# Two conditional residual linear layers with masked weights and low-rank update

A Trainium2 kernel in raw Bass, and a series of changes to it. Each change is traced through the code, then its result is given.

Here KT = 8, HT = 4, XG = 4 and PAIR = 2. For each batch the Vector engine forms layer-0 weight sums as mask times a coefficient plus w0 in a ring of six slots, after Pool has added the identity to the entries that hold diagonal blocks; with coeff_neg added, the Scalar engine writes their high part and Vector the low part. The Tensor engine multiplies high and low parts with the x pairs into PSUM banks, and Scalar and Vector turn the sums into a high and low y. Layer 1 adds a low-rank term and runs as plain block products for batches 0 and 1, and from batch FIRST on as a Winograd scheme on the combined weights T1 to T4. Counting semaphores order the engines: every wait names a running total, so the order of the calls on a queue decides what a count means.

## The inputs

The reference program's inputs, by name, type and shape:

~~~text
x: float32 [8, 256, 1024]
condB_coeff: float32 [8]
itok_B_0_23: int32 [8]
mask_Bx4096x4096_ik1: int32 [8, 1024, 1024]
L0_cond_W: float32 [1024, 1024]
L0_cond_b: float32 [1024]
L1_cond_W: float32 [1024, 1024]
L1_cond_b: float32 [1024]
L1_cond_lora_As: float32 [32, 1024, 16]
L1_cond_lora_Bs: float32 [32, 16, 1024]
~~~

## The kernel

This version passes the check below. Parts that the changes do not touch are left out, as marked.

~~~python
from contextlib import ExitStack
import concourse.bass as bass
from concourse import mybir
ALU = mybir.AluOpType
ACT = mybir.ActivationFunctionType
F32 = mybir.dt.float32
F32R = mybir.dt.float32r
I32 = mybir.dt.int32
P = 128
BANK = 512
RING = 6
SCALING = 2.0
def cond_residual_two_layers(nc, x, cols, slot_ids, mask, w0, w1, b1, lora_a, lora_b, out):
    NB, XG, _, PAIR, T = x.shape
    KT = XG * PAIR
    D = KT * P
    SLOTS, _, _, R = lora_a.shape
    ST = T // P
    HALF = D // 2
    HT = KT // 2
    HALVED = 4
    FIRST = 2
    B_HI, B_ALL = 6 * R, 7 * R
# ... lines 24 to 27 left out
    Y_ORDER = (Y11, S3, V12, Y22, S1, S2, S4)
    W11, W12, W21, W22, T1, T2, T4 = range(7)
    T3 = W12
    T_SUMS = [(T1, k) for k in range(HT)] + [(T3, 0), (T2, 0), (T3, 1), (T2, 1), (T4, 0), (T4, 1)]
    T_ORDER = [(t, c) for t in (T1, T3, T4, T2) for c in range(2)]
    with ExitStack() as ctx:
        def sb(name, shape, dt):
            return ctx.enter_context(nc.sbuf_tensor(name, shape, dt))
        def sem(name):
            return ctx.enter_context(nc.semaphore(name))
# ... lines 38 to 73 left out
        banks = [ctx.enter_context(nc.psum_tensor(f"bank{j}", [P, BANK], F32)) for j in range(8)]
        SETS = ((5, 6, 7, 0), (1, 2, 3, 4))
# ... lines 76 to 122 left out
        y_hi_done = sem("y_hi_done")
        y_lo_done = sem("y_lo_done")
        h_full = sem("h_full")
        h_hi_done = sem("h_hi_done")
        h_lo_done = sem("h_lo_done")
        w12_read = sem("w12_read")
        p_full = sem("p_full")
        p_copied = sem("p_copied")
        p_added = sem("p_added")
        z_full = sem("z_full")
        z_done = sem("z_done")
        z_added = sem("z_added")
        out_v = out.rearrange("b (s p) n -> b s p n", p=P)
        w1_u = w1.rearrange("k p o -> p k o")
        def pair(b, u):
            return (u + PAIR) % XG if b == 0 and u < HT else u % HT
        def slot(buf, e):
            return buf[:, e % RING, :].rearrange("p (k o) -> p k o", k=PAIR)
        def entry(b, k):
            return KT * b + k
        def has_diagonal(b, k):
            return pair(b, k) // PAIR == k // HT
        def diagonals(b, k, h=1):
            if b == 0 and k < HALVED:
                return PAIR * (k - PAIR) + h + 1
            return PAIR + HT * b + (k + 1 if k < PAIR else k + 1 - HT)
        def need(eng, s, n):
            if n > 0:
                eng.wait_ge(s, n)
        def mask_landed(eng, e):
            eng.wait_ge(ring_in[e % RING], 16 * (e // RING + 1))
        def w0_landed(eng, e):
            eng.wait_ge(w0_in[e % RING], 16 * (e // RING + 1))
        def parts(b, k, h=1):
            return 2 * k + h + 1 if b == 0 and k < HALVED else KT * b + k + HALVED + 1
        def first_bank(o):
            return banks[SETS[1][o % HT]][:, 0:T]
        def layer0_bank(b, o):
            return banks[SETS[(b + o // HT) % 2][o % HT]]
        def layer1_bank(b, i):
            return banks[SETS[b % 2][i]]
        def h_bank(b):
            return banks[SETS[1][3] if b == 0 else SETS[(b + 1) % 2][0]]
        def by_rows(ap):
            return ap.rearrange("p (s t) -> p s t", s=ST)
        def y_count(b, o):
            return KT * b + o + 1
# ... lines 170 to 176 left out
        def winograd(b):
            return b >= FIRST
        def y_rows(o):
            return slice(Y11, Y21 + 1) if o < HT else slice(Y12, Y22 + 1)
        def y_parts(b, n):
            if winograd(b):
                return KT + XG * (FIRST - 1) + len(Y_ORDER) * (b - FIRST) + Y_ORDER.index(n) + 1
            return n + 1 if b == 0 else KT + XG * (b - 1) + n // PAIR + 1
        def s_count(b, n):
            return 4 * (b - FIRST) + (S3, S1, S2, S4).index(n) + 1
        def t_sums(t, i):
            return T_SUMS.index((t, i)) + 1
        def t_count(t, c):
            return T_ORDER.index((t, c)) + 1
        def t_raw(t):
            return w1_raw[0][:, T4] if t == T3 else w1_raw[1][:, t]
        def z_rows_of(b, i):
            return ((1, 1), (1, 0), (0, 0), (0, 1))[i] if winograd(b) else (i // 2, i % 2)
        def z_piece(b, i):
            s, n = z_rows_of(b, i)
            return z_rows[:, s, n * HALF:(n + 1) * HALF]
        def z_place(b, i):
            return (2, 1, 0, 3).index(i) + 1 if winograd(b) else i + 1
        def z_read(eng, b, i):
            if winograd(b):
                eng.wait_ge(z_added, 4 * (b - FIRST) + z_place(b, i))
            else:
                eng.wait_ge(z_done, 4 * b + z_place(b, i))
        X, V, W, Y = range(4)
# ... lines 206 to 223 left out
            def load_w1(k):
                j = PAIR * (k // HT)
                sp.dma_start(w1_raw[1][:, j:j + PAIR, k % HT, :],
                             w1[k].rearrange("p (n o) -> p n o", n=PAIR)).then_inc(w1_in[k], 16)
            def load_quarter(t, c, n, s):
                sp.dma_start(w1_raw[1][:, t, PAIR * c:PAIR * (c + 1), :],
                             w1_u[:, HT + PAIR * c:HT + PAIR * (c + 1), n * HALF:(n + 1) * HALF]).then_inc(s, 16)
            def load_x(b, g):
                if b > 0:
                    block_read(sp, b - 1, KT - 1)
                sp.dma_start(x_raw[:, g], x[b, g]).then_inc(x_in[g], 16)
# ... lines 235 to 273 left out
        def _(pool):
# ... lines 275 to 281 left out
            pool.tensor_scalar(coeff_neg[:], coeff_all, -1.0, None, ALU.mult).then_inc(coeff_done, 1)
            def w0_diagonal(b, k):
                e = entry(b, k)
                for i in range(PAIR):
                    if b == 0 and k < HALVED and i == 0:
                        pool.wait_ge(w0_first[k], 16)
                    else:
                        w0_landed(pool, e)
                    at = (PAIR * pair(b, k) + i) % HT * P
                    blk = slot(w0_at, e)[:, i, at:at + P]
                    ins = pool.tensor_tensor(blk, blk, ident[:], ALU.add)
                    if b == 0 and k < HALVED or i == PAIR - 1:
                        ins.then_inc(w0_diag, 1)
            def w1_diagonal(k):
                pool.wait_ge(w1_in[k], 16)
                blk = w1_raw[1][:, W11 if k < HT else W22, k % HT, (k % HT) * P:(k % HT + 1) * P]
                pool.tensor_tensor(blk, blk, ident[:], ALU.add).then_inc(w1_diag, 1)
            def lora_a_diff(b):
                pool.wait_ge(a_in, 16 * (b + 1))
                need(pool, a_lo_done, b)
                pool.tensor_tensor(a_raw[:, KT:KT + HT, :], a_raw[:, HT:KT, :], a_raw[:, 0:HT, :],
                                   ALU.subtract).then_inc(a_diff_done, 1)
            def lora_a_low(b):
                pool.wait_ge(a_hi_done, b + 1)
                pool.tensor_tensor(a_parts[:, :, 1, :], a_raw[:], a_parts[:, :, 0, :].bitcast(F32),
                                   ALU.subtract).then_inc(a_lo_done, 1)
            def lora_b_low(b, n):
                if n == 0:
                    pool.wait_ge(a_lo_done, b + 1)
                pool.wait_ge(b_tmp_done, 2 * b + n + 1)
                cols = slice(n * HALF, (n + 1) * HALF)
                pool.tensor_tensor(b_stack[B_HI:B_ALL, cols], b_raw[B_HI:B_ALL, cols],
                                   b_tmp[B_HI:B_ALL, :].bitcast(F32), ALU.subtract).then_inc(b_lo_done, 1)
            w0_diagonal(0, PAIR)
            w0_diagonal(0, PAIR + 1)
            for k in range(HT):
                w1_diagonal(k)
# ... lines 319 to 327 left out
            pool.dma_start(b_stack[B_ALL + 1:B_ALL + 2, :], b1_parts[:, 1, :]).then_inc(b1_done, 16)
            w0_diagonal(0, KT - 2)
            w0_diagonal(0, KT - 1)
            lora_a_diff(0)
            for k in range(HT, KT):
                w1_diagonal(k)
            lora_a_low(0)
            lora_b_low(0, 0)
            pool.wait_ge(b_lo_done, 1)
            w0_diagonal(1, 0)
            w0_diagonal(1, 1)
            pool.wait_ge(w0_diag, diagonals(1, 1))
            lora_b_low(0, 1)
            for b in range(1, NB):
                pool.wait_ge(b_lo_done, 2 * b)
                w0_diagonal(b, KT - 2)
                w0_diagonal(b, KT - 1)
                if b + 1 < NB:
                    w0_diagonal(b + 1, 0)
                    w0_diagonal(b + 1, 1)
                lora_a_diff(b)
                lora_a_low(b)
                lora_b_low(b, 0)
                lora_b_low(b, 1)
        @block.tensor
        def _(pe):
            def warm_up(n):
                for _ in range(n):
                    pe.transpose(banks[SETS[0][0]][:, 0:P], ident[:], ident[:])
            def first_high(u, i, o):
                w = slot(wc_hi, entry(0, u))[:, i, (o % HT) * P:(o % HT + 1) * P]
                for n in range(2):
                    pe.matmul(first_bank(o), w, x_two[:, pair(0, u), n, i, :], start=(u % HT == 0 and i == 0 and n == 0), stop=False,
                              skip_group_check=True)
            def first_low(u, i, o):
                last = u % HT == HT - 1 and i == PAIR - 1
                w = slot(wc_lo, entry(0, u))[:, i, (o % HT) * P:(o % HT + 1) * P]
                ins = pe.matmul(first_bank(o), w, x_two[:, pair(0, u), 0, i, :], start=False, stop=last, skip_group_check=True)
                if last:
                    ins.then_inc(y_full, 1)
                return ins
            def layer0_first(h):
                outs = range(HT * h, HT * (h + 1))
                if h == 1:
                    pe.wait_ge(y_lo_done, y_parts(0, HT - 1))
                for u in outs:
                    pe.wait_ge(x_lo_done, u % HT + 1)
                    for n, blocks in enumerate([[i] for i in range(PAIR)] if u < HALVED or u % HT == HT - 1 else [range(PAIR)]):
                        pe.wait_ge(wc_hi_done, parts(0, u, n) if u < HALVED else parts(0, u))
                        for part in [[o] for o in outs] if u % HT == HT - 1 and blocks[0] == PAIR - 1 else [outs]:
                            for i in blocks:
                                for o in part:
                                    first_high(u, i, o)
                            pe.wait_ge(wc_lo_done, parts(0, u, n) if u < HALVED else parts(0, u))
                            for i in blocks:
                                for o in part:
                                    ins = first_low(u, i, o)
                    if u % HT < HT - 1:
                        ins.then_inc(block_used, 1)
            def bank_free(b, o):
                i = o % HT
                if o >= HT:
                    z_read(pe, b - 1, i)
                elif b == 1:
                    pe.wait_ge(y_lo_done, y_parts(0, HT + i))
                    if i == 3:
                        pe.wait_ge(h_lo_done, 1)
                else:
                    pe.wait_ge(y_sum_done, KT * (b - 2) + HT + i + 1)
                    if i == 0:
                        pe.wait_ge(h_lo_done, b)
            def unit_high(b, u, k, o):
                if k == 0:
                    bank_free(b, o)
                w = slot(wc_hi, entry(b, u))[:, k % PAIR, (o % HT) * P:(o % HT + 1) * P]
                pe.matmul(layer0_bank(b, o)[:, 0:2 * T], w, x_two[:, k // PAIR, :, k % PAIR, :], start=(k == 0), stop=False,
                          skip_group_check=True)
            def unit_low(b, u, k, o):
                w = slot(wc_lo, entry(b, u))[:, k % PAIR, (o % HT) * P:(o % HT + 1) * P]
                ins = pe.matmul(layer0_bank(b, o)[:, 0:T], w, x_two[:, k // PAIR, 0, k % PAIR, :], start=False, stop=(k == KT - 1),
                                skip_group_check=True)
                if k == KT - 1:
                    ins.then_inc(y_full, 1)
                return ins
            def layer0_units(b, units):
                h = units[0] // HT
                outs = range(HT * h, HT * (h + 1))
                for u in units:
                    pe.wait_ge(x_lo_done, XG * b + u % HT + 1)
                    pe.wait_ge(wc_hi_done, parts(b, u))
                    for k in range(PAIR * (u % HT), PAIR * (u % HT + 1)):
                        for o in outs:
                            unit_high(b, u, k, o)
                for u in units:
                    pe.wait_ge(wc_lo_done, parts(b, u))
                    ks = range(PAIR * (u % HT), PAIR * (u % HT + 1))
                    if u % HT < HT - 1:
                        for k in ks:
                            for o in outs:
                                ins = unit_low(b, u, k, o)
                        ins.then_inc(block_used, 1)
                    else:
                        for o in outs:
                            for k in ks:
                                unit_low(b, u, k, o)
            def layer0_half(b, h):
                if b > FIRST:
                    n = HT if h == 1 else PAIR
                    for u in range(HT * h, HT * (h + 1), n):
                        layer0_units(b, range(u, u + n))
                    return
                for u in range(HT * h, HT * (h + 1)):
                    pe.wait_ge(x_lo_done, XG * b + u % HT + 1)
                    pe.wait_ge(wc_hi_done, parts(b, u))
                    for k in range(PAIR * (u % HT), PAIR * (u % HT + 1)):
                        outs = range(HT * h, HT * (h + 1))
                        for part in [[o] for o in outs] if k == KT - 1 else [outs]:
# ... lines 445 to 447 left out
                            for o in part:
                                ins = unit_low(b, u, k, o)
                    if u % HT < HT - 1:
                        ins.then_inc(block_used, 1)
            def product(bank, q, j, k, start):
                for n, (yp, wp) in enumerate(((0, 0), (0, 1), (1, 0))):
                    ins = pe.matmul(bank[:], y_two[:, q, k, yp, :], w1_two[wp][:, j, k, :],
                                    start=(start and k == 0 and n == 0), stop=False, skip_group_check=True)
                return ins
            def plain(b, i, k):
                s, n = z_rows_of(b, i)
                j = k // HT
                return product(layer1_bank(b, i), 2 * j + s, PAIR * j + n, k % HT, j == 0)
            def low_rank(hs, q, a, k, start):
                return pe.matmul(hs, a_parts[:, a, :, :], y_two[:, q, k, :, :], start=start, stop=False,
                                 skip_group_check=True)
            def plain_low_rank(b):
                pe.wait_ge(a_lo_done, b + 1)
                for k in range(KT):
                    ins = low_rank(h_bank(b)[0:2 * R, :], y_rows(k), k, k % HT, k == 0)
                ins.then_inc(h_full, 1)
            def winograd_low_rank(b):
                pe.wait_ge(a_lo_done, b + 1)
# ... lines 471 to 475 left out
                for k in range(HT):
                    ins = low_rank(hs[:, 2 * P:4 * P], Y22, KT + k, k, False)
                ins.then_inc(h_full, 1)
            def close(b, i):
                pe.wait_ge(h_hi_done, 3 * (b + 1))
# ... lines 481 to 486 left out
                pe.matmul(layer1_bank(b, i)[:], h_stack[:, s * P:(s + 1) * P], b_stack[:, n * HALF:(n + 1) * HALF],
                          start=False, stop=True, skip_group_check=True).then_inc(z_full, 1)
            def all_banks(k, yp, wp):
                h = k // HT
# ... lines 491 to 495 left out
            def low_weights(k):
                pe.wait_ge(w1_lo_done, k + 1)
                all_banks(k, 0, 1)
# ... lines 499 to 512 left out
            def layer1_plain(b):
# ... lines 514 to 519 left out
                if b == FIRST - 1:
                    ins.then_inc(w12_read, 1)
                pe.wait_ge(y_lo_done, y_parts(b, KT - 1))
                plain_low_rank(b)
# ... lines 524 to 529 left out
            def layer1_winograd(b):
# ... lines 531 to 539 left out
                whole(X, Y11, W11, True).then_inc(p_full, 1)
                whole(V, S3, T3, True).then_inc(p_full, 1)
                whole(W, V12, W21, True)
                pe.wait_ge(p_copied, copied + 2)
# ... lines 544 to 548 left out
                pe.wait_ge(p_copied, copied + 1)
                whole(X, S2, T2, False).then_inc(p_full, 1)
                close(b, W)
                close(b, V)
                pe.wait_ge(y_lo_done, y_parts(b, S4))
                pe.wait_ge(p_added, b - FIRST + 1)
                for k in range(HT):
                    product(layer1_bank(b, Y), S4, W22, k, False)
# ... lines 557 to 575 left out
        def _(act):
            def weights_high(b, k):
                e = entry(b, k)
                for lo, hi in ((0, HALF), (HALF, D)) if b == 0 and k < HALVED else ((0, D),):
                    act.wait_ge(sum_done, parts(b, k, lo // HALF))
                    act.activation(wc_hi[:, e % RING, lo:hi], sums[:, e % RING, lo:hi], ACT.Identity,
                                   bias=coeff_neg[:, b:b + 1]).then_inc(wc_hi_done, 1)
            def w1_high(k):
                act.wait_ge(w1_in[k], 16)
                act.wait_ge(w1_diag, k + 1)
                j = PAIR * (k // HT)
                act.activation(w1_two[0][:, j:j + PAIR, k % HT, :], w1_raw[1][:, j:j + PAIR, k % HT, :],
                               ACT.Copy).then_inc(w1_hi_done, 1)
            def w12_copy(k):
                act.wait_ge(w1_in[k], 16)
                act.activation(t_raw(T3)[:, k, :], w1_raw[1][:, W12, k, :], ACT.Copy).then_inc(w12_copied, 1)
            def t_high(t, c):
                act.wait_ge(t_sum_done, t_sums(t, PAIR * c + 1 if t == T1 else c))
                if t == T3:
                    act.wait_ge(w12_read, 1)
                elif t == T4:
                    act.wait_ge(t_lo_done, t_count(T3, c))
                ks = slice(PAIR * c, PAIR * (c + 1))
                act.activation(w1_two[0][:, t, ks, :], t_raw(t)[:, ks, :], ACT.Copy).then_inc(t_hi_done, 1)
            def x_high(b, g):
                g = pair(b, g)
                act.wait_ge(x_in[g], 16 * (b + 1))
                act.activation(x_two[:, g, 0], x_raw[:, g], ACT.Copy).then_inc(x_hi_done, 1)
            def y_high_first(o):
                act.wait_ge(y_full, o + 1)
                act.activation(y_two[:, y_rows(o), o % HT, 0, :], by_rows(first_bank(o)), ACT.Identity,
                               bias=b0_cols[:, o:o + 1]).then_inc(y_hi_done, 1)
            def y_copy(b, o):
                act.wait_ge(y_full, y_count(b, o))
                act.activation(y_raw[:, y_rows(o), o % HT, 1, :], by_rows(layer0_bank(b, o)[:, T:2 * T]), ACT.Identity,
                               bias=b0_cols[:, o:o + 1]).then_inc(y_copied, 1)
            def y_high_pair(b, g):
                act.wait_ge(y_sum_done, KT * (b - 1) + PAIR * (g + 1))
                o = PAIR * g
                ks = slice(o % HT, o % HT + PAIR)
                act.activation(y_two[:, y_rows(o), ks, 0, :], y_raw[:, y_rows(o), ks, 1, :],
                               ACT.Copy).then_inc(y_hi_done, 1)
            def y_high(b, n):
                if n in (Y11, V12, Y22):
                    act.wait_ge(y_sum_done, KT * (b - 1) + (HT if n == Y11 else KT))
                else:
                    act.wait_ge(s_done, s_count(b, n))
                at = S4 if n == V12 else S2 if n == S3 else n
                act.activation(y_two[:, n, :, 0, :], y_raw[:, at, :, 1, :], ACT.Copy).then_inc(y_hi_done, 1)
            def h_high(b):
                act.wait_ge(h_full, b + 1)
                hs = h_bank(b)[:].rearrange("p (s n t) -> p n s t", s=ST, n=2)
                for lo, hi, n in ((0, 2 * R, 0), (2 * R, 4 * R, 1), (B_HI, B_ALL, 0)):
                    act.activation(by_rows(h_stack[lo:hi, :]), hs[0:hi - lo, n], ACT.Copy,
                                   scale=SCALING).then_inc(h_hi_done, 1)
            def p_copy(b, n):
                i, to = ((X, W), (V, X), (X, Y))[n]
                act.wait_ge(p_full, 4 * (b - FIRST) + (1, 2, 4)[n])
                s, _ = z_rows_of(b, to)
                act.wait_ge(z_out[s], 16 * b)
                act.activation(z_piece(b, to), layer1_bank(b, i)[:], ACT.Copy).then_inc(p_copied, 1)
            def z_copy(b, i):
                act.wait_ge(z_full, 4 * b + z_place(b, i))
                s, _ = z_rows_of(b, i)
                need(act, z_out[s], 16 * b)
                act.activation(z_piece(b, i), layer1_bank(b, i)[:], ACT.Copy).then_inc(z_done, 1)
            def store(b, s, lo=0, hi=D):
                for i in range(4):
                    rows, n = z_rows_of(b, i)
                    if rows == s and lo <= n * HALF < hi:
                        z_read(act, b, i)
                act.dma_start(out_v[b, s][:, lo:hi], z_rows[:, s, lo:hi]).then_inc(z_out[s], 16)
            def lora_a_high(b):
                act.wait_ge(a_diff_done, b + 1)
                need(act, h_full, b)
                act.activation(a_parts[:, :, 0, :], a_raw[:], ACT.Copy).then_inc(a_hi_done, 1)
            def lora_b_high(b):
                act.wait_ge(b_in, 16 * (b + 1))
                act.activation(b_stack[0:B_HI, :], b_raw[0:B_HI, :], ACT.Copy).then_inc(b_hi_done, 1)
            def lora_b_copy(b, n):
                need(act, b_lo_done, 2 * b + n)
                act.activation(b_tmp[B_HI:B_ALL, :], b_raw[B_HI:B_ALL, n * HALF:(n + 1) * HALF],
                               ACT.Copy).then_inc(b_tmp_done, 1)
            act.dma_start(cols_all[:], cols).then_inc(cols_in, 16)
            act.dma_start(slot(mask_at, 0)[:, 0, :], mask[0, pair(0, 0), 0][:, 0, :]).then_inc(mask_first[0], 16)
            x_high(0, 0)
            act.wait_ge(fill_done, 2)
            act.activation(h_stack[B_HI:P, :], fill_ones[B_HI:P, :], ACT.Copy).then_inc(stacks_set, 1)
            act.activation(b_stack[B_HI:P, :], fill_zeros[B_HI:P, :], ACT.Copy).then_inc(stacks_set, 1)
            act.wait_ge(coeff_done, 2)
            weights_high(0, 0)
            x_high(0, 1)
            act.dma_start(ids[:], slot_ids).then_inc(ids_in, 16)
            act.dma_start(b1_raw[:], b1).then_inc(b1_in, 16)
            weights_high(0, 1)
            for u in range(2, HT):
                x_high(0, u)
                weights_high(0, u)
            act.wait_ge(cols_in, 16)
            w1_high(0)
            w12_copy(0)
            for o in range(HT):
                y_high_first(o)
            w1_high(1)
            w12_copy(1)
# ... lines 681 to 684 left out
            for u in range(HT, KT):
                weights_high(0, u)
            lora_a_high(0)
            w1_high(HT)
            lora_b_high(0)
            for o in range(HT, KT):
                y_high_first(o)
            lora_b_copy(0, 0)
            for k in range(HT + 1, KT):
                w1_high(k)
            lora_b_copy(0, 1)
            weights_high(1, 0)
            x_high(1, 0)
            x_high(1, 1)
            weights_high(1, 1)
            h_high(0)
            x_high(1, 2)
            x_high(1, 3)
            weights_high(1, 2)
            weights_high(1, 3)
            for i in range(4):
                z_copy(0, i)
            for u in range(HT, KT - 1):
                weights_high(1, u)
            store(0, 0)
            store(0, 1)
            t_high(T1, 0)
            for o in range(HT - 1):
                y_copy(1, o)
            weights_high(1, KT - 1)
            y_copy(1, HT - 1)
            y_high_pair(1, 0)
            y_high_pair(1, 1)
            t_high(T1, 1)
            lora_b_high(1)
            lora_b_copy(1, 0)
            lora_a_high(1)
            for o in range(HT, KT):
                y_copy(1, o)
            y_high_pair(1, 2)
            y_high_pair(1, 3)
            lora_b_copy(1, 1)
            weights_high(2, 0)
            weights_high(2, 1)
            h_high(1)
            weights_high(2, 2)
            weights_high(2, 3)
            for g in range(XG):
                x_high(2, g)
            t_high(T3, 0)
            z_copy(1, 0)
            t_high(T3, 1)
            for i in range(1, 4):
                z_copy(1, i)
            weights_high(2, 4)
            t_high(T4, 0)
            weights_high(2, 5)
            t_high(T4, 1)
            weights_high(2, KT - 2)
            store(1, 0)
            store(1, 1)
            y_copy(2, 0)
            y_copy(2, 1)
            weights_high(2, KT - 1)
            y_copy(2, 2)
            y_copy(2, 3)
            y_high(2, Y11)
            y_high(2, S3)
            t_high(T2, 0)
            t_high(T2, 1)
            lora_a_high(2)
            for o in range(HT, KT):
                y_copy(2, o)
            y_high(2, V12)
            y_high(2, Y22)
            lora_b_high(2)
            lora_b_copy(2, 0)
            p_copy(2, 0)
            y_high(2, S1)
            p_copy(2, 1)
            y_high(2, S2)
            y_high(2, S4)
            lora_b_copy(2, 1)
            def next_high(b):
                if b + 1 < NB:
                    weights_high(b + 1, 0)
                    weights_high(b + 1, 1)
                    if b == FIRST:
                        h_high(b)
                    x_high(b + 1, 0)
                    x_high(b + 1, 1)
                if b == FIRST:
                    p_copy(b, 2)
                else:
                    h_high(b)
                if b + 1 < NB:
                    weights_high(b + 1, PAIR)
                    x_high(b + 1, 2)
                    x_high(b + 1, 3)
                if b > FIRST:
                    p_copy(b, 2)
                if b + 1 < NB:
                    weights_high(b + 1, HT - 1)
                    weights_high(b + 1, HT)
                    weights_high(b + 1, HT + 1)
            next_high(FIRST)
            for b in range(FIRST + 1, NB):
                weights_high(b, KT - 2)
                store(b - 1, 0)
                store(b - 1, 1)
                for o in range(HT):
                    y_copy(b, o)
                weights_high(b, KT - 1)
                y_high(b, Y11)
                y_high(b, S3)
                lora_b_high(b)
                lora_b_copy(b, 0)
                lora_a_high(b)
                for o in range(HT, KT):
                    y_copy(b, o)
                y_high(b, V12)
                y_high(b, Y22)
                lora_b_copy(b, 1)
                p_copy(b, 0)
                y_high(b, S1)
                p_copy(b, 1)
                y_high(b, S2)
                y_high(b, S4)
# ... lines 813 to 819 left out
        def _(dve):
            def weights_sum(b, k, h=None):
                e = entry(b, k)
                lo, hi = (0, D) if h is None else (HALF * h, HALF * (h + 1))
                if h == 0:
                    dve.wait_ge(mask_first[k], 16)
                else:
                    mask_landed(dve, e)
                if has_diagonal(b, k):
                    dve.wait_ge(w0_diag, diagonals(b, k) if h is None else diagonals(b, k, h))
                elif h == 0:
                    dve.wait_ge(w0_first[k], 16)
                else:
                    w0_landed(dve, e)
                dve.scalar_tensor_tensor(out=sums[:, e % RING, lo:hi], in0=mask_at[:, e % RING, lo:hi],
                                         scalar=coeff_two[:, b:b + 1], in1=w0_at[:, e % RING, lo:hi],
                                         op0=ALU.mult, op1=ALU.add).then_inc(sum_done, 1)
            def weights_low(b, k, h=None):
                lo, hi = (0, D) if h is None else (HALF * h, HALF * (h + 1))
                n = parts(b, k) if h is None else parts(b, k, h)
                dve.wait_ge(wc_hi_done, n)
                dve.wait_ge(sum_done, n)
                e = entry(b, k)
                dve.scalar_tensor_tensor(out=wc_lo[:, e % RING, lo:hi], in0=sums[:, e % RING, lo:hi],
                                         scalar=coeff_neg[:, b:b + 1], in1=wc_hi[:, e % RING, lo:hi].bitcast(F32),
                                         op0=ALU.add, op1=ALU.subtract).then_inc(wc_lo_done, 1)
            def step(b, k):
                if k < KT - 1:
                    weights_sum(b, k + 1)
                weights_low(b, k)
            def w1_low(k):
                dve.wait_ge(w1_hi_done, k + 1)
                if k < HT:
                    dve.wait_ge(t_sum_done, t_sums(T1, k))
                    dve.wait_ge(w12_copied, k + 1)
                j = PAIR * (k // HT)
                dve.tensor_tensor(w1_two[1][:, j:j + PAIR, k % HT, :], w1_raw[1][:, j:j + PAIR, k % HT, :],
                                  w1_two[0][:, j:j + PAIR, k % HT, :].bitcast(F32),
                                  ALU.subtract).then_inc(w1_lo_done, 1)
            def w22_diagonal(c):
                dve.wait_ge(w22_in[c], 16)
                for k in range(PAIR * c, PAIR * (c + 1)):
                    blk = t_raw(T2)[:, k, k * P:(k + 1) * P]
                    ins = dve.tensor_tensor(blk, blk, ident[:], ALU.add)
                ins.then_inc(t_diag, 1)
            def t1_sum(k):
                dve.wait_ge(w1_in[k], 16)
                dve.wait_ge(w1_diag, k + 1)
                dve.tensor_tensor(t_raw(T1)[:, k, :], w1_raw[1][:, W12, k, :], w1_raw[1][:, W11, k, :],
                                  ALU.subtract).then_inc(t_sum_done, 1)
            def t_sum(t, c):
                ks = slice(PAIR * c, PAIR * (c + 1))
                if t == T3:
                    dve.wait_ge(t_diag, c + 1)
                    dve.wait_ge(w12_copied, PAIR * (c + 1))
                    p, q = t_raw(T2), t_raw(T3)
                elif t == T2:
                    dve.wait_ge(t_sum_done, t_sums(T3, c))
                    p, q = t_raw(T2), t_raw(T1)
                else:
                    dve.wait_ge(w21_in[c], 16)
                    dve.wait_ge(t_sum_done, t_sums(T2, c))
                    p, q = t_raw(T4), t_raw(T2)
                dve.tensor_tensor(t_raw(t)[:, ks, :], p[:, ks, :], q[:, ks, :], ALU.subtract).then_inc(t_sum_done, 1)
            def t_low(t, c):
                ks = slice(PAIR * c, PAIR * (c + 1))
                dve.wait_ge(t_hi_done, t_count(t, c))
                dve.tensor_tensor(w1_two[1][:, t, ks, :], t_raw(t)[:, ks, :],
                                  w1_two[0][:, t, ks, :].bitcast(F32), ALU.subtract).then_inc(t_lo_done, 1)
            def x_low(b, g):
                dve.wait_ge(x_hi_done, XG * b + g + 1)
                g = pair(b, g)
                dve.tensor_tensor(x_two[:, g, 1], x_raw[:, g], x_two[:, g, 0].bitcast(F32), ALU.subtract).then_inc(x_lo_done, 1)
            def y_low_first(o):
                dve.wait_ge(y_hi_done, o + 1)
                dve.scalar_tensor_tensor(out=y_two[:, y_rows(o), o % HT, 1, :], in0=by_rows(first_bank(o)),
                                         scalar=b0_cols[:, o:o + 1], in1=y_two[:, y_rows(o), o % HT, 0, :].bitcast(F32),
                                         op0=ALU.add, op1=ALU.subtract).then_inc(y_lo_done, 1)
            def y_sum(b, o):
                dve.wait_ge(y_copied, KT * (b - 1) + o + 1)
                ys = y_raw[:, y_rows(o), o % HT, 1, :]
                dve.tensor_tensor(ys, by_rows(layer0_bank(b, o)[:, 0:T]), ys, ALU.add).then_inc(y_sum_done, 1)
            def y_low_pair(b, g):
                dve.wait_ge(y_hi_done, y_parts(b, PAIR * g))
                o = PAIR * g
                ks = slice(o % HT, o % HT + PAIR)
                dve.tensor_tensor(y_two[:, y_rows(o), ks, 1, :], y_raw[:, y_rows(o), ks, 1, :],
                                  y_two[:, y_rows(o), ks, 0, :].bitcast(F32), ALU.subtract).then_inc(y_lo_done, 1)
            def y_add(b, n):
                def at(q):
                    return y_raw[:, q, :, 1, :]
# ... lines 911 to 925 left out
            def y_low(b, n):
                dve.wait_ge(y_hi_done, y_parts(b, n))
                at = S4 if n == V12 else S2 if n == S3 else n
                dve.tensor_tensor(y_two[:, n, :, 1, :], y_raw[:, at, :, 1, :],
                                  y_two[:, n, :, 0, :].bitcast(F32), ALU.subtract).then_inc(y_lo_done, 1)
            def h_low(b):
                dve.wait_ge(h_hi_done, 3 * (b + 1))
                hs = h_bank(b)[:].rearrange("p (s n t) -> p n s t", s=ST, n=2)
                dve.scalar_tensor_tensor(out=by_rows(h_stack[4 * R:6 * R, :]), in0=hs[0:2 * R, 0], scalar=SCALING,
                                         in1=by_rows(h_stack[0:2 * R, :]).bitcast(F32),
                                         op0=ALU.mult, op1=ALU.subtract).then_inc(h_lo_done, 1)
            def p_add(b):
                dve.wait_ge(p_full, 4 * (b - FIRST) + 3)
                dve.wait_ge(p_copied, 3 * (b - FIRST) + 2)
                to = z_piece(b, X)
                dve.tensor_tensor(to, layer1_bank(b, Y)[:], to, ALU.add).then_inc(p_added, 1)
            def z_add(b, i):
                dve.wait_ge(z_full, 4 * b + z_place(b, i))
                if i == X:
                    dve.wait_ge(p_added, b - FIRST + 1)
                else:
                    dve.wait_ge(p_copied, 3 * (b - FIRST) + (1 if i == W else 3))
                if i == V:
                    dve.wait_ge(z_out[1], 16 * b)
                of = z_piece(b, Y if i == V else i)
                dve.tensor_tensor(z_piece(b, i), layer1_bank(b, i)[:], of, ALU.add).then_inc(z_added, 1)
            dve.memset(fill_ones[B_HI:P, :], 1.0).then_inc(fill_done, 1)
            dve.memset(fill_zeros[B_HI:P, :], 0.0).then_inc(fill_done, 1)
            x_low(0, 0)
            dve.wait_ge(coeff_done, 2)
            weights_sum(0, 0, 0)
            weights_sum(0, 0, 1)
            weights_low(0, 0, 0)
            for u in range(1, HT):
                weights_low(0, u - 1, 1)
                weights_sum(0, u, 0)
                x_low(0, u)
                weights_sum(0, u, 1)
                weights_low(0, u, 0)
            weights_low(0, HT - 1, 1)
            dve.wait_ge(cols_in, 16)
            t1_sum(0)
            y_low_first(0)
            w1_low(0)
            y_low_first(1)
            t1_sum(1)
            w1_low(1)
# ... lines 973 to 975 left out
            w1_low(2)
            weights_sum(0, HT)
            for u in range(HT, KT):
                step(0, u)
            t1_sum(HT - 1)
            w1_low(HT - 1)
            y_low_first(HT)
            w1_low(HT)
            y_low_first(HT + 1)
            w1_low(HT + 1)
            y_low_first(HT + 2)
            y_low_first(HT + 3)
            weights_sum(1, 0)
            w1_low(HT + 2)
            weights_sum(1, 1)
            w1_low(HT + 3)
            x_low(1, 0)
            weights_low(1, 0)
            h_low(0)
            x_low(1, 1)
            weights_low(1, 1)
            weights_sum(1, 2)
            x_low(1, 2)
            x_low(1, 3)
            weights_sum(1, 3)
            weights_low(1, 2)
            step(1, 3)
            step(1, 4)
            step(1, 5)
            weights_low(1, 6)
            weights_sum(1, 7)
            y_sum(1, 0)
            y_sum(1, 1)
            weights_low(1, 7)
            y_sum(1, 2)
            y_sum(1, 3)
            y_low_pair(1, 0)
            y_low_pair(1, 1)
            w22_diagonal(0)
            t_sum(T3, 0)
            t_sum(T2, 0)
            t_low(T1, 0)
            w22_diagonal(1)
            t_sum(T3, 1)
            for o in range(HT, KT):
                y_sum(1, o)
            weights_sum(2, 0)
            y_low_pair(1, 2)
            y_low_pair(1, 3)
            weights_sum(2, 1)
            weights_low(2, 0)
            weights_sum(2, 2)
            weights_low(2, 1)
            h_low(1)
            t_sum(T2, 1)
            weights_sum(2, 3)
            weights_low(2, 2)
            t_low(T1, 1)
            for g in range(XG):
                x_low(2, g)
            weights_low(2, 3)
            t_sum(T4, 0)
            weights_sum(2, 4)
            t_sum(T4, 1)
            weights_low(2, 4)
            t_low(T3, 0)
            weights_sum(2, 5)
            t_low(T3, 1)
            weights_low(2, 5)
            t_low(T4, 0)
            weights_sum(2, KT - 2)
            t_low(T4, 1)
            weights_low(2, KT - 2)
            weights_sum(2, KT - 1)
            for o in range(HT):
                y_sum(2, o)
            weights_low(2, KT - 1)
            y_add(2, S3)
            y_low(2, Y11)
            y_low(2, S3)
            t_low(T2, 0)
            for o in range(HT, KT):
                y_sum(2, o)
            y_add(2, S1)
            y_low(2, V12)
            t_low(T2, 1)
            y_add(2, S2)
            y_low(2, Y22)
# ... lines 1064 to 1067 left out
            def next_low(b):
                if b + 1 < NB:
                    weights_sum(b + 1, 0)
                    step(b + 1, 0)
                    weights_low(b + 1, 1)
# ... lines 1073 to 1120 left out
def kernel(x, condB_coeff, itok_B_0_23, mask_Bx4096x4096_ik1, L0_cond_W, L0_cond_b, L1_cond_W, L1_cond_b,
# ... lines 1122 to 1127 left out
    NB, T, D = x.shape
    KT = D // P
    given = {"x": x.reshape(NB, T, KT // 2, 2, P).transpose(0, 2, 4, 3, 1),
# ... lines 1131 to 1134 left out
             "lora_a": la.reshape(la.shape[0], KT, P, la.shape[2]).transpose(0, 2, 1, 3), "lora_b": np.tile(np.asarray(L1_cond_lora_Bs), (1, 7, 1))}
    arrays, args = {}, []
    for name, a in given.items():
        a = np.ascontiguousarray(a)
        arrays[f"in_{name}"] = a
        args.append(nc.dram_tensor(f"in_{name}", a.shape, mybir.dt.from_np(a.dtype), kind="ExternalInput").ap())
    args.append(nc.dram_tensor("out", (NB, T, D), F32, kind="ExternalOutput").ap())
# ... lines 1142 to 1145 left out
~~~

## The check

Each version is built for the chip and then run in the instruction-level simulator with its race detector on. The run must end, and the outputs must be finite and agree with the reference within bounds. A version can fail by a data race (a PSUM bank conflict among them), a semaphore race, a deadlock, NaN or inf, wrong values, a read of memory that it has not written, or a refusal by the build. The simulator fills memory that was never written with NaN and refuses most reads of bytes that still belong to an earlier tile.

## Change 1, to the kernel above

~~~diff
--- before.py
+++ after.py
@@ -135,7 +135,7 @@
         out_v = out.rearrange("b (s p) n -> b s p n", p=P)
         w1_u = w1.rearrange("k p o -> p k o")
         def pair(b, u):
-            return (u + PAIR) % XG if b == 0 and u < HT else u % HT
+            return (u + PAIR) % XG if (u < HT if b == 0 else u >= HT) else u % HT
         def slot(buf, e):
             return buf[:, e % RING, :].rearrange("p (k o) -> p k o", k=PAIR)
         def entry(b, k):
@@ -145,7 +145,9 @@
         def diagonals(b, k, h=1):
             if b == 0 and k < HALVED:
                 return PAIR * (k - PAIR) + h + 1
-            return PAIR + HT * b + (k + 1 if k < PAIR else k + 1 - HT)
+            if b == 0:
+                return k + 1 - PAIR
+            return HT * b + (k + 1 if k < PAIR else k + 1 - PAIR)
         def need(eng, s, n):
             if n > 0:
                 eng.wait_ge(s, n)
@@ -340,8 +342,8 @@
             lora_b_low(0, 1)
             for b in range(1, NB):
                 pool.wait_ge(b_lo_done, 2 * b)
-                w0_diagonal(b, KT - 2)
-                w0_diagonal(b, KT - 1)
+                w0_diagonal(b, HT)
+                w0_diagonal(b, HT + 1)
                 if b + 1 < NB:
                     w0_diagonal(b + 1, 0)
                     w0_diagonal(b + 1, 1)
@@ -400,11 +402,11 @@
                 if k == 0:
                     bank_free(b, o)
                 w = slot(wc_hi, entry(b, u))[:, k % PAIR, (o % HT) * P:(o % HT + 1) * P]
-                pe.matmul(layer0_bank(b, o)[:, 0:2 * T], w, x_two[:, k // PAIR, :, k % PAIR, :], start=(k == 0), stop=False,
+                pe.matmul(layer0_bank(b, o)[:, 0:2 * T], w, x_two[:, pair(b, u), :, k % PAIR, :], start=(k == 0), stop=False,
                           skip_group_check=True)
             def unit_low(b, u, k, o):
                 w = slot(wc_lo, entry(b, u))[:, k % PAIR, (o % HT) * P:(o % HT + 1) * P]
-                ins = pe.matmul(layer0_bank(b, o)[:, 0:T], w, x_two[:, k // PAIR, 0, k % PAIR, :], start=False, stop=(k == KT - 1),
+                ins = pe.matmul(layer0_bank(b, o)[:, 0:T], w, x_two[:, pair(b, u), 0, k % PAIR, :], start=False, stop=(k == KT - 1),
                                 skip_group_check=True)
                 if k == KT - 1:
                     ins.then_inc(y_full, 1)
@@ -792,9 +794,9 @@
                 weights_high(b, KT - 2)
                 store(b - 1, 0)
                 store(b - 1, 1)
+                weights_high(b, KT - 1)
                 for o in range(HT):
                     y_copy(b, o)
-                weights_high(b, KT - 1)
                 y_high(b, Y11)
                 y_high(b, S3)
                 lora_b_high(b)
~~~

For batches after the first, the second-half layer-0 entries take their x pairs in rotated order, with diagonals, Pool's calls and the matmul slices rewritten, and weights_high(b, KT - 1) moves ahead of y_copy. Two things are to be checked: whether diagonals(b, k) equals the w0_diag total once that entry's w0_diagonal finishes, and whether weights_high(b, KT - 1) gets its sum_done without those y_copy calls.

Pool raises w0_diag once per row block in w0_diagonal(0, PAIR) and w0_diagonal(0, PAIR + 1), which gives 4, and once per call afterwards: (0, KT - 2) makes 5, (0, KT - 1) makes 6, (1, 0) makes 7. The new line `return HT * b + (k + 1 if k < PAIR else k + 1 - PAIR)` has no PAIR in front, so diagonals(1, 0) is 4 + 1 = 5.

has_diagonal(1, 0) holds, so weights_sum(1, 0) takes no w0_landed, and its w0_diag wait is its only guard against Pool's write in w0_at slot 8 % 6 = 2. It passes after w0_diagonal(0, KT - 2). w1_low(HT + 1), earlier on the Vector queue, proves Pool done through w1_diagonal(HT + 1), but two more w1_diagonal calls, lora_a_low(0) and lora_b_low(0, 0) stand before w0_diagonal(1, 0) adds ident into slot 2. Vector's read and Pool's write of that slot are unordered.

The moved weights_high(b, KT - 1) waits for weights_sum, whose body waits on ring landings and w0_diag, not on y_copied. Its loop begins at batch 3, so the batch-1 conflict is met first.

Verdict: it fails with a data race.

Result: the version failed with a data race.

~~~text
RaceCondition: Single-core race (core 0)
READ(ring_raw_53) without proper synchronization with prior op WRITE(ring_raw_53) which is Pool instruction #33, but this READ is only synchronized with Pool instructions through #28.
Prior Instruction I-563 :  PL TensorTensor wait:S[w0_in2]>=32 out=[dt.float32@ring_raw_53_set+2048:[[12288, 128], [1, 128]]] in=[dt.float32@ring_raw_53_set+2048:[[12288, 128], [1, 128]], dt.float32@ident_set:[[128, 128], [1, 128]]] op=AluOpType.add 
[cut]
~~~

## Change 2, to the kernel above

~~~diff
--- before.py
+++ after.py
@@ -135,7 +135,7 @@
         out_v = out.rearrange("b (s p) n -> b s p n", p=P)
         w1_u = w1.rearrange("k p o -> p k o")
         def pair(b, u):
-            return (u + PAIR) % XG if b == 0 and u < HT else u % HT
+            return (u + PAIR) % XG if (u < HT if b == 0 else u >= HT) else u % HT
         def slot(buf, e):
             return buf[:, e % RING, :].rearrange("p (k o) -> p k o", k=PAIR)
         def entry(b, k):
@@ -145,7 +145,7 @@
         def diagonals(b, k, h=1):
             if b == 0 and k < HALVED:
                 return PAIR * (k - PAIR) + h + 1
-            return PAIR + HT * b + (k + 1 if k < PAIR else k + 1 - HT)
+            return PAIR + HT * b + (k + 1 if k < PAIR else k + 1 - (HT if b == 0 else PAIR))
         def need(eng, s, n):
             if n > 0:
                 eng.wait_ge(s, n)
@@ -340,8 +340,8 @@
             lora_b_low(0, 1)
             for b in range(1, NB):
                 pool.wait_ge(b_lo_done, 2 * b)
-                w0_diagonal(b, KT - 2)
-                w0_diagonal(b, KT - 1)
+                w0_diagonal(b, HT)
+                w0_diagonal(b, HT + 1)
                 if b + 1 < NB:
                     w0_diagonal(b + 1, 0)
                     w0_diagonal(b + 1, 1)
@@ -400,11 +400,11 @@
                 if k == 0:
                     bank_free(b, o)
                 w = slot(wc_hi, entry(b, u))[:, k % PAIR, (o % HT) * P:(o % HT + 1) * P]
-                pe.matmul(layer0_bank(b, o)[:, 0:2 * T], w, x_two[:, k // PAIR, :, k % PAIR, :], start=(k == 0), stop=False,
+                pe.matmul(layer0_bank(b, o)[:, 0:2 * T], w, x_two[:, pair(b, u), :, k % PAIR, :], start=(k == 0), stop=False,
                           skip_group_check=True)
             def unit_low(b, u, k, o):
                 w = slot(wc_lo, entry(b, u))[:, k % PAIR, (o % HT) * P:(o % HT + 1) * P]
-                ins = pe.matmul(layer0_bank(b, o)[:, 0:T], w, x_two[:, k // PAIR, 0, k % PAIR, :], start=False, stop=(k == KT - 1),
+                ins = pe.matmul(layer0_bank(b, o)[:, 0:T], w, x_two[:, pair(b, u), 0, k % PAIR, :], start=False, stop=(k == KT - 1),
                                 skip_group_check=True)
                 if k == KT - 1:
                     ins.then_inc(y_full, 1)
~~~

For batches after the first, the second-half layer-0 entries take their x pairs in rotated order, and diagonals, Pool's w0_diagonal calls and the x_two slices in the matmuls follow pair. Two things are to be checked: whether the x_two pair read in unit_high and unit_low matches the weight rows in that ring slot, and whether diagonals(b, k) equals the w0_diag total after that entry's w0_diagonal.

From batch 1 on, pair(b, u) gives 2, 3, 0, 1 for u = 4 to 7. pair names a slot's weight rows: the first mask load reads `mask[0, pair(0, 0), 0]` into slot 0, and w0_diagonal places ident by `PAIR * pair(b, k) + i`. unit_high and unit_low now read `x_two[:, pair(b, u), ...]` with row block k % PAIR, so rows and x agree. k still runs 0 to 7 over the four entries, so start and stop keep their places. For u = 4 the x_lo_done wait names only the batch's first pair, but u = 3 of the first half, earlier on the same queue, has waited for XG * b + 4.

From batch 1 on, has_diagonal now holds for k = 0, 1, 4, 5. Pool reaches 6 in batch 0, then (1, 0) 7, (1, 1) 8, (1, HT) 9, (1, HT + 1) 10, (2, 0) 11. diagonals returns 5 and 6 for (0, 6) and (0, 7), then 7, 8, 2 + 4 + 3 = 9 and 10, and both sides grow by 4 per batch. w0_diagonal waits for its own entry to land, so the count also proves the landing.

Verdict: it passes the check.

Result: the version passed the check.

## Change 3, to the kernel above

~~~diff
--- before.py
+++ after.py
@@ -135,7 +135,7 @@
         out_v = out.rearrange("b (s p) n -> b s p n", p=P)
         w1_u = w1.rearrange("k p o -> p k o")
         def pair(b, u):
-            return (u + PAIR) % XG if b == 0 and u < HT else u % HT
+            return (u + PAIR) % XG if (u < HT if b == 0 else u >= HT) else u % HT
         def slot(buf, e):
             return buf[:, e % RING, :].rearrange("p (k o) -> p k o", k=PAIR)
         def entry(b, k):
@@ -145,7 +145,7 @@
         def diagonals(b, k, h=1):
             if b == 0 and k < HALVED:
                 return PAIR * (k - PAIR) + h + 1
-            return PAIR + HT * b + (k + 1 if k < PAIR else k + 1 - HT)
+            return PAIR + HT * b + (k + 1 if k < PAIR else k + 1 - (HT if b == 0 else PAIR))
         def need(eng, s, n):
             if n > 0:
                 eng.wait_ge(s, n)
~~~

The x pair order of second-half layer-0 entries is rotated for batches after the first by editing pair, and diagonals gets a matching offset. Two things are to be checked: whether Pool's w0_diagonal calls name exactly the entries for which has_diagonal is true, in the order diagonals counts, and whether the x_two pair that unit_high and unit_low read matches the weight rows in the slot.

From batch 1 on the new pair gives 2, 3, 0, 1 for k = 4 to 7. pair names a slot's weight rows: the first mask load reads `mask[0, pair(0, 0), 0]` into slot 0, and has_diagonal compares pair(b, k) // PAIR with k // HT. It now holds for k = 0, 1, 4, 5, and diagonals(1, 4) is 2 + 4 + 3 = 9. Pool still calls `w0_diagonal(b, KT - 2)` and `w0_diagonal(b, KT - 1)`, so increment 9 comes from (1, 6). weights_sum(1, 4) passes with no identity in its slot, while (1, 6), rows of x blocks 0 and 1 for outputs 4 to 7, gains identity blocks off the diagonal.

unit_high and unit_low keep `x_two[:, k // PAIR, ...]`. For u = 4, k is 0 and 1, so x pair 0 multiplies the rows of pair 2. For u = 5, 6, 7 the x pairs are 1, 2, 3 against rows 3, 0, 1.

No wait catches either fault. Both enter the same PSUM sums, so outputs 4 to 7 of layer 0 are wrong in every batch from 1 on.

Verdict: it gives wrong values.

Result: the version gave wrong values.

~~~text
output 0 (8, 256, 1024): relative error 5.132e-01 (under 2e-2 is asked for); farthest at (3, 77, 845): -5.6305670738220215 for 19.347387313842773
~~~

## Change 4, to the kernel above

~~~diff
--- before.py
+++ after.py
@@ -733,13 +733,14 @@
                 x_high(2, g)
             t_high(T3, 0)
             z_copy(1, 0)
-            t_high(T3, 1)
-            for i in range(1, 4):
-                z_copy(1, i)
             weights_high(2, 4)
+            z_copy(1, 1)
             t_high(T4, 0)
             weights_high(2, 5)
-            t_high(T4, 1)
+            z_copy(1, 2)
+            t_high(T2, 1)
+            t_high(T3, 1)
+            z_copy(1, 3)
             weights_high(2, KT - 2)
             store(1, 0)
             store(1, 1)
@@ -750,8 +751,7 @@
             y_copy(2, 3)
             y_high(2, Y11)
             y_high(2, S3)
-            t_high(T2, 0)
-            t_high(T2, 1)
+            t_high(T4, 1)
             lora_a_high(2)
             for o in range(HT, KT):
                 y_copy(2, o)
~~~

On the Scalar queue the batch-1 z_copy calls are interleaved with weights_high and t_high calls, and the t_high calls for T2, T3 and T4 are rearranged. Two things are to be checked: whether each t_hi_done count that t_low takes from T_ORDER is reached by the t_high of that same half, and whether both halves of T2 in w1_two[0] are written before they are read.

T_ORDER gives (T1, 0) 1, (T1, 1) 2, (T3, 0) 3, (T3, 1) 4, (T4, 0) 5, (T4, 1) 6, (T2, 0) 7, (T2, 1) 8. The Scalar queue now issues (T1, 0), (T1, 1), (T3, 0), (T4, 0), (T2, 1), (T3, 1), (T4, 1), so increment 4 of t_hi_done comes from t_high(T4, 0).

On the Vector queue t_low(T3, 1) follows weights_sum(2, 5) and waits for 4. t_high(T4, 0) releases it to read w1_two[0][:, T3, 2:4], which t_high(T3, 1) has yet to write. That write waits for t_sum_done 7 and w12_read 1. weights_high(2, 5) ahead of it waits for sum_done 26, raised by weights_sum(2, 5), one instruction before t_low(T3, 1). Nothing orders the Scalar write behind the Vector read, and the read can find the W12 values that w1_high left there.

For T2, t_high(T2, 0) is gone: t_low(T2, 0) passes on 7 from (T4, 1) over an unwritten half, and seven calls never reach the 8 that t_low(T2, 1) awaits. Both stand later on the Vector queue, so the T3 conflict is met first.

Verdict: it fails with a data race.

Result: the version failed with a data race.

~~~text
RaceCondition: Single-core race (core 0)
WRITE(w1_two0_51) without proper synchronization with prior op READ(w1_two0_51) which is DVE instruction #113, but this WRITE is only synchronized with DVE instructions through #112.
Prior Instruction I-4283 : DVE TensorTensor wait:S[t_hi_done]>=4 out=[dt.float32r@w1_two1_52_set+3072:[[14336, 128], [1, 1024]]] in=[dt.float32@w1_raw0_49_set+13312:[[14336, 128], [1, 1024]], dt.float32@w1_two0_51_set+3072:[[14336, 128], [1, 1024]]] op=AluOpType.subtract  update:S[t_lo_done]++1
Current Instruction I-3503 : ACT Activation wait:S[w12_read]>=1 out=[dt.float32r@w1_two0_51_set+3072:[[14336, 128], [1, 1024]]] in=[dt.float32@w1_raw0_49_set+13312:[[14336, 128], [1, 1024]], 0, 1, 0] func=ActivationFunctionType.Copy  update:S[t_hi_done]++1
~~~

## Change 5, to the kernel above

~~~diff
--- before.py
+++ after.py
@@ -662,6 +662,7 @@
             act.wait_ge(fill_done, 2)
             act.activation(h_stack[B_HI:P, :], fill_ones[B_HI:P, :], ACT.Copy).then_inc(stacks_set, 1)
             act.activation(b_stack[B_HI:P, :], fill_zeros[B_HI:P, :], ACT.Copy).then_inc(stacks_set, 1)
+            x_high(0, 0)
             act.wait_ge(coeff_done, 2)
             weights_high(0, 0)
             x_high(0, 1)
@@ -697,9 +698,9 @@
             x_high(1, 0)
             x_high(1, 1)
             weights_high(1, 1)
-            h_high(0)
             x_high(1, 2)
             x_high(1, 3)
+            h_high(0)
             weights_high(1, 2)
             weights_high(1, 3)
             for i in range(4):
@@ -724,10 +725,10 @@
             y_high_pair(1, 2)
             y_high_pair(1, 3)
             lora_b_copy(1, 1)
-            weights_high(2, 0)
-            weights_high(2, 1)
+            t_high(T2, 0)
+            for u in range(3):
+                weights_high(2, u)
             h_high(1)
-            weights_high(2, 2)
             weights_high(2, 3)
             for g in range(XG):
                 x_high(2, g)
~~~

The Scalar queue gains an x_high(0, 0) call before the coeff_done wait and a t_high(T2, 0) call before weights_high(2, 0), and h_high(0) moves behind two x_high calls. Two things are to be checked: whether each x_hi_done count that x_low awaits means its own pair in x_two is final, and whether t_hi_done rises in the order that T_ORDER gives.

x_high(0, 0) writes x_two[:, 2, 0], since pair(0, 0) is 2, and raises x_hi_done to 1. The second call comes after the fill_done wait and two copies into h_stack and b_stack. Its only wait, x_in[2] at 16, was met by the first call. No wait places this write behind the first write, or behind x_low(0, 0), which reads the same bytes from count 1 on. It is an unordered rewrite.

The count does harm besides. The second call makes 2, the count x_low(0, 1) awaits, while x_high(0, 1), the writer of x_two[:, 3, 0], now makes 3. That read comes later than the rewrite, which stands ahead of the coeff_done wait.

t_hi_done is at 2 after the T1 halves, so the new t_high(T2, 0) makes 3, which T_ORDER gives to (T3, 0). t_low(T3, 0) awaits that number. This fault comes just ahead of the batch-2 weights, far behind the rewrite.

Verdict: it fails with a data race.

Result: the version failed with a data race.

~~~text
RaceCondition: Single-core race (core 0)
WRITE(x_two_56) without proper synchronization with prior op WRITE(x_two_56) which is Activation instruction #3, but this WRITE is only synchronized with Activation instructions through #0.
Prior Instruction I-3288 : ACT Activation wait:S[x_in2]>=16 out=[dt.float32r@x_two_56_set+2048:[[4096, 128], [1, 512]]] in=[dt.float32@x_both_55_set+2560:[[4096, 128], [1, 512]], 0, 1, 0] func=ActivationFunctionType.Copy  update:S[x_hi_done]++1
Current Instruction I-3293 : ACT Activation wait:S[x_in2]>=16 out=[dt.float32r@x_two_56_set+2048:[[4096, 128], [1, 512]]] in=[dt.float32@x_both_55_set+2560:[[4096, 128], [1, 512]], 0, 1, 0] func=ActivationFunctionType.Copy  update:S[x_hi_done]++1
~~~

## Change 6, on top of change 2

~~~diff
--- before.py
+++ after.py
@@ -697,9 +697,9 @@
             x_high(1, 0)
             x_high(1, 1)
             weights_high(1, 1)
-            h_high(0)
             x_high(1, 2)
             x_high(1, 3)
+            h_high(0)
             weights_high(1, 2)
             weights_high(1, 3)
             for i in range(4):
@@ -724,22 +724,23 @@
             y_high_pair(1, 2)
             y_high_pair(1, 3)
             lora_b_copy(1, 1)
-            weights_high(2, 0)
-            weights_high(2, 1)
+            t_high(T2, 0)
+            for u in range(3):
+                weights_high(2, u)
             h_high(1)
-            weights_high(2, 2)
             weights_high(2, 3)
             for g in range(XG):
                 x_high(2, g)
             t_high(T3, 0)
             z_copy(1, 0)
-            t_high(T3, 1)
-            for i in range(1, 4):
-                z_copy(1, i)
             weights_high(2, 4)
+            z_copy(1, 1)
             t_high(T4, 0)
             weights_high(2, 5)
-            t_high(T4, 1)
+            z_copy(1, 2)
+            t_high(T2, 1)
+            t_high(T3, 1)
+            z_copy(1, 3)
             weights_high(2, KT - 2)
             store(1, 0)
             store(1, 1)
~~~

On the Scalar queue h_high(0) moves behind two x_high calls, batch-1 z_copy calls are interleaved with weights_high, and t_high calls for T2, T3 and T4 are added, moved or removed. Two things are to be checked: whether every half in T_ORDER has exactly one t_high into w1_two[0], and whether each t_hi_done count awaited by t_low is reached by that same half.

The Scalar queue now issues t_high as (T1, 0), (T1, 1), (T2, 0), (T3, 0), (T4, 0), (T2, 1), (T3, 1) and, behind y_high(2, S3), (T2, 0) and (T2, 1) again. Both T2 halves are written twice and (T4, 1) never, so t_low(T4, 1) passes on 6 from t_high(T2, 1) over an unwritten half.

T_ORDER gives (T3, 0) 3 and (T3, 1) 4. t_low(T3, 0) passes on 3 from t_high(T2, 0), but weights_low(2, 4) ahead of it waits for weights_high(2, 4), which stands behind t_high(T3, 0) on a queue that the Trainium skill (PSUM — Partial Sum Buffer) calls strict FIFO. t_low(T3, 1) passes on 4 from t_high(T3, 0) and reads w1_two[0][:, T3, 2:4].

t_high(T3, 1) writes there after waits for t_sum_done 7 and w12_read 1. weights_high(2, 5) before it waits for sum_done 26 from weights_sum(2, 5), the Vector instruction just ahead of t_low(T3, 1). Read and write are unordered. t_low(T4, 1) comes later on the Vector queue, so this conflict is met first.

Verdict: it fails with a data race.

Result: the version failed with a data race.

~~~text
RaceCondition: Single-core race (core 0)
WRITE(w1_two0_51) without proper synchronization with prior op READ(w1_two0_51) which is DVE instruction #113, but this WRITE is only synchronized with DVE instructions through #112.
Prior Instruction I-4286 : DVE TensorTensor wait:S[t_hi_done]>=4 out=[dt.float32r@w1_two1_52_set+3072:[[14336, 128], [1, 1024]]] in=[dt.float32@w1_raw0_49_set+13312:[[14336, 128], [1, 1024]], dt.float32@w1_two0_51_set+3072:[[14336, 128], [1, 1024]]] op=AluOpType.subtract  update:S[t_lo_done]++1
Current Instruction I-3505 : ACT Activation wait:S[w12_read]>=1 out=[dt.float32r@w1_two0_51_set+3072:[[14336, 128], [1, 1024]]] in=[dt.float32@w1_raw0_49_set+13312:[[14336, 128], [1, 1024]], 0, 1, 0] func=ActivationFunctionType.Copy  update:S[t_hi_done]++1
~~~
